# A change to a kernel

A Trainium2 kernel in Tile for eight cores. Each change is traced through the code before it is run; then its result is given, and at the end why.

## The inputs

From the reference program:

~~~python
kernel_name = 'mk_prb_d1_jaxref_r2_cb913a'
_drawn_inputs = setup_float32
def setup_float32(seed: int=0):
    np.random.seed(seed)
    _w = jnp.asarray
    def _L0_attn_setup():
        import jax, jax.numpy as jnp
        import numpy as np
        D_EMB = 512
        D_ATTN = 512
        NUM_HEADS = 16
        HEAD_DIM = D_ATTN // NUM_HEADS
        SEQ = 1024
        BS = 2
        key = jax.random.key(0)
        ks = jax.random.split(key, 6)
        s = 1.0 / np.sqrt(D_EMB)
        return {'x': jax.random.normal(ks[0], (BS, SEQ, D_EMB), dtype=jnp.float32), 'W_q': jax.random.uniform(ks[1], (D_ATTN, D_EMB), jnp.float32, -s, s), 'W_k': jax.random.uniform(ks[2], (D_ATTN, D_EMB), jnp.float32, -s, s), 'W_v': jax.random.uniform(ks[3], (D_ATTN, D_EMB), jnp.float32, -s, s), 'W_o': jax.random.uniform(ks[4], (D_ATTN, D_ATTN), jnp.float32, -s, s), 'b_o': jax.random.uniform(ks[5], (D_ATTN,), jnp.float32, -s, s)}
    _L0_attn_in = _L0_attn_setup()
    def _L0_ffn_setup():
        import jax, jax.numpy as jnp
        import numpy as np
        DIM = 512
        def _reference_tuple_inner(x, W_r, W_k, W_v, mu_r, mu_k):
            B, T, C = x.shape
            x_prev = jnp.concatenate([jnp.zeros((B, 1, C), x.dtype), x[:, :-1, :]], axis=1)
            xr = mu_r * x + (1.0 - mu_r) * x_prev
            xk = mu_k * x + (1.0 - mu_k) * x_prev
            r = jax.nn.sigmoid(jnp.einsum('btc,dc->btd', xr, W_r))
            k = jnp.einsum('btc,dc->btd', xk, W_k)
            k_act = jnp.square(jax.nn.relu(k))
            out = r * jnp.einsum('btc,dc->btd', k_act, W_v)
            new_state = x[:, -1, :]
            return (out, new_state)
        key = jax.random.key(0)
        ks = jax.random.split(key, 6)
        B, T, C = (8, 1024, DIM)
        x = jax.random.normal(ks[0], (B, T, C), dtype=jnp.float32)
        s = 1.0 / np.sqrt(C)
        W_r = jax.random.uniform(ks[1], (C, C), jnp.float32, -s, s)
        W_k = jax.random.uniform(ks[2], (C, C), jnp.float32, -s, s)
        W_v = jax.random.uniform(ks[3], (C, C), jnp.float32, -s, s)
        mu_r = jax.random.uniform(ks[4], (C,), jnp.float32)
        mu_k = jax.random.uniform(ks[5], (C,), jnp.float32)
        return {'x': x, 'W_r': W_r, 'W_k': W_k, 'W_v': W_v, 'mu_r': mu_r, 'mu_k': mu_k}
    _L0_ffn_in = _L0_ffn_setup()
    _d = {'L0_attn_x': _L0_attn_in['x'], 'L0_attn_W_q': _L0_attn_in['W_q'], 'L0_attn_W_k': _L0_attn_in['W_k'], 'L0_attn_W_v': _L0_attn_in['W_v'], 'L0_attn_W_o': _L0_attn_in['W_o'], 'L0_attn_b_o': _L0_attn_in['b_o'], 'L0_ffn_W_r': _L0_ffn_in['W_r'], 'L0_ffn_W_k': _L0_ffn_in['W_k'], 'L0_ffn_W_v': _L0_ffn_in['W_v'], 'L0_ffn_mu_r': _L0_ffn_in['mu_r'], 'L0_ffn_mu_k': _L0_ffn_in['mu_k']}
    _x0 = _d['L0_attn_x']
    _d['L0_attn_x'] = jax.random.normal(jax.random.fold_in(jax.random.key(0), 1), (4, 2048, 512), dtype=_x0.dtype)
    del _x0
    return _d
def setup_float32(seed=0):
    import zlib
    import numpy as np
    out = dict(_drawn_inputs(seed))
    spreads = {}
    factors = {'L0_attn_W_q': 6.755, 'L0_attn_W_k': 6.449, 'L0_ffn_W_r': 3.158, 'L0_ffn_mu_r': 6.455}
    for name, (base, spread) in spreads.items():
        noise = np.random.default_rng([zlib.crc32(name.encode()), seed]).standard_normal(out[name].shape)
        drawn = base * np.exp(spread * noise) if base else spread * noise
        out[name] = jnp.asarray(drawn.astype(out[name].dtype))
    for name, factor in factors.items():
        out[name] = (out[name] * factor).astype(out[name].dtype)
    return out
def setup_inputs():
    return {k: jnp.asarray(v).astype(jnp.bfloat16) for k, v in setup_float32(0).items()}
~~~

## The kernel

This version passes the check below. Parts that the changes do not touch are left out, as marked.

~~~python
import types
import numpy as np
import ml_dtypes
import concourse.bass as bass
from concourse import mybir
from concourse.libnrt import PhysicalAddress, get_dma_mask_from_physical, logical_to_physical_core_id
from concourse.kernels.custom_comms.operand import DstId, remote_transfer
BF = mybir.dt.bfloat16
F32 = mybir.dt.float32
I32 = mybir.dt.int32
OP = mybir.AluOpType
ACTF = mybir.ActivationFunctionType
# ... lines 13 to 18 left out
def exact_path(tc, ins, outs, ident_d):
    nc = tc.nc
    xf = ins["L0_attn_x"][:, :, :].rearrange("b t c -> (b t) c")
    of = outs[0][:, :, :].rearrange("b t c -> (b t) c")
    names = {"Q": "L0_attn_W_q", "K": "L0_attn_W_k", "V": "L0_attn_W_v", "O": "L0_attn_W_o", "r": "L0_ffn_W_r", "k": "L0_ffn_W_k", "v": "L0_ffn_W_v"}
    with tc.sbuf_pool(name="fb", bufs=1) as fb, tc.sbuf_pool(name="fw", bufs=2) as fw, tc.psum_pool(name="fs", bufs=1) as fs, tc.psum_pool(name="fm", bufs=2) as fm, tc.psum_pool(name="fc", bufs=2) as fc:
        ident = fb.tile([128, 128], BF, name="f_id")
        nc.sync.dma_start(out=ident[:], in_=ident_d[:, :])
        WT = {}
        for n in names:
            w = fw.tile([128, 4, 512], BF, name="f_w", tag="f_w")
            nc.sync.dma_start(out=w[:], in_=ins[names[n]][:, :].rearrange("(n p) c -> p n c", p=128))
            WT[n] = fb.tile([128, 4, 512], BF, name="f_wt" + n)
            for k in range(4):
                m = fm.tile([128, 512], BF, name="f_m", tag="f_m")
                for a in range(4):
                    nc.tensor.transpose(m[:, a * 128:(a + 1) * 128], w[:, a, k * 128:(k + 1) * 128], ident[:])
                nc.vector.tensor_copy(WT[n][:, k, :], m[:])
        mask = fb.tile([128, 4096], BF, name="f_mask")
        nc.gpsimd.memset(mask[:], 0.0)
        nc.gpsimd.affine_select(mask[:], mask[:], [[-1, 4096]], OP.is_ge, -1e9, base=2048, channel_multiplier=1)
        bo = fb.tile([128, 512], BF, name="f_bo")
        nc.sync.dma_start(out=bo[:], in_=ins["L0_attn_b_o"][:].unsqueeze(0).to_broadcast([128, 512]))
        mu = fb.tile([128, 2, 4], BF, name="f_mu")
        for i, n in enumerate(["L0_ffn_mu_r", "L0_ffn_mu_k"]):
            nc.sync.dma_start(out=mu[:, i, :], in_=ins[n][:].rearrange("(n p) -> p n", p=128))
        om = fb.tile([128, 2, 4], F32, name="f_om")
        nc.vector.tensor_scalar(om[:], mu[:], -1.0, 1.0, OP.mult, OP.add)
        xnT = fb.tile([128, 4, 2049], BF, name="f_xnT")
        nc.gpsimd.memset(xnT[:, :, 0:1], 0.0)
        QK = [fb.tile([128, 4, 2048], BF, name=f"f_qk{i}") for i in range(2)]
        V = fb.tile([128, 16, 512], BF, name="f_V")
        with tc.For_i(0, 4, 1) as b:
            for t in range(16):
                x = fw.tile([128, 512], BF, name="f_x", tag="f_x")
                nc.sync.dma_start(out=x[:], in_=xf[bass.ds(b * 2048 + t * 128, 128), :])
# ... lines 55 to 70 left out
                m = fm.tile([128, 4, 128], BF, name="f_m", tag="f_m")
                for k in range(4):
                    nc.tensor.transpose(m[:, k, :], xn[:, k * 128:(k + 1) * 128], ident[:])
                nc.vector.tensor_copy(xnT[:, :, 1 + t * 128:129 + t * 128], m[:])
            for i, n in enumerate("QK"):
                for g in range(4):
                    for c in range(4):
                        m = fm.tile([128, 512], F32, name="f_m", tag="f_m")
                        for k in range(4):
                            nc.tensor.matmul(m[:], lhsT=WT[n][:, k, g * 128:(g + 1) * 128], rhs=xnT[:, k, 1 + c * 512:513 + c * 512], start=k == 0, stop=k == 3)
                        nc.vector.tensor_copy(QK[i][:, g, c * 512:(c + 1) * 512], m[:])
            for t in range(16):
                m = fm.tile([128, 512], F32, name="f_m", tag="f_m")
                for k in range(4):
                    nc.tensor.matmul(m[:], lhsT=xnT[:, k, 1 + t * 128:129 + t * 128], rhs=WT["V"][:, k, :], start=k == 0, stop=k == 3)
                nc.vector.tensor_copy(V[:, t, :], m[:])
            with tc.For_i(0, 16, 1) as qt:
                x = fw.tile([128, 512], BF, name="f_x", tag="f_x")
                nc.sync.dma_start(out=x[:], in_=xf[bass.ds(b * 2048 + qt * 128, 128), :])
                qs = fb.tile([128, 4, 128], BF, name="f_qs")
                nc.vector.tensor_copy(qs[:], QK[0][:, :, bass.ds(qt * 128, 128)])
                xs = fb.tile([128, 4, 129], BF, name="f_xs")
                nc.vector.tensor_copy(xs[:], xnT[:, :, bass.ds(qt * 128, 129)])
                mk = fb.tile([128, 2048], BF, name="f_mk")
                nc.vector.tensor_copy(mk[:], mask[:, bass.ds(2048 - qt * 128, 2048)])
                ctx = fb.tile([128, 512], BF, name="f_ctx")
                for h in range(16):
# ... lines 98 to 101 left out
                    sm = fb.tile([128, 2048], F32, name="f_sm", tag="f_sm")
# ... lines 103 to 106 left out
                    P = fb.tile([128, 2048], BF, name="f_P", tag="f_P")
# ... lines 108 to 110 left out
                    PT = fb.tile([128, 16, 128], BF, name="f_PT", tag="f_PT")
                    for j in range(4):
                        m = fm.tile([128, 4, 128], BF, name="f_m", tag="f_m")
                        for i in range(4):
                            nc.tensor.transpose(m[:, i, :], P[:, (4 * j + i) * 128:(4 * j + i + 1) * 128], ident[:])
                        nc.vector.tensor_copy(PT[:, 4 * j:4 * j + 4, :], m[:])
                    cc = fc.tile([128, 32], F32, name="f_c", tag="f_c")
                    for t in range(16):
                        nc.tensor.matmul(cc[:], lhsT=PT[:, t, :], rhs=V[:, t, h * 32:(h + 1) * 32], start=t == 0, stop=t == 15)
                    nc.vector.tensor_scalar(ctx[:, h * 32:(h + 1) * 32], cc[:], l[:, 0:1], None, OP.mult)
                d = fb.tile([128, 4, 128], BF, name="f_d")
                nc.vector.tensor_tensor(d[:], xs[:, :, 0:128], xs[:, :, 1:129], OP.subtract)
                xx = [fb.tile([128, 4, 128], BF, name=f"f_xx{i}") for i in range(2)]
                for i in range(2):
                    for k in range(4):
                        nc.vector.scalar_tensor_tensor(xx[i][:, k, :], d[:, k, :], om[:, i, k:k + 1], xs[:, k, 1:129], OP.mult, OP.add)
                m = fm.tile([128, 512], F32, name="f_m", tag="f_m")
                for k in range(4):
                    nc.tensor.matmul(m[:], lhsT=xx[0][:, k, :], rhs=WT["r"][:, k, :], start=k == 0, stop=k == 3)
                th = fb.tile([128, 512], F32, name="f_th")
                nc.scalar.activation(th[:], m[:], ACTF.Tanh, scale=0.5)
                ka = fb.tile([128, 4, 128], BF, name="f_ka")
                kr = fb.tile([128, 128], BF, name="f_kr")
                for a in range(4):
                    m = fm.tile([128, 128], F32, name="f_m", tag="f_m")
                    for k in range(4):
                        nc.tensor.matmul(m[:], lhsT=WT["k"][:, k, a * 128:(a + 1) * 128], rhs=xx[1][:, k, :], start=k == 0, stop=k == 3)
                    nc.vector.tensor_scalar(kr[:], m[:], float(np.sqrt(0.5)), 0.0, OP.mult, OP.max)
                    nc.vector.tensor_tensor(ka[:, a, :], kr[:], kr[:], OP.mult)
                m = fm.tile([128, 512], F32, name="f_m", tag="f_m")
                for k in range(4):
                    nc.tensor.matmul(m[:], lhsT=ka[:, k, :], rhs=WT["v"][:, k, :], start=k == 0, stop=k == 3)
# ... lines 143 to 145 left out
                m = fm.tile([128, 4, 128], BF, name="f_m", tag="f_m")
                for k in range(4):
                    nc.tensor.transpose(m[:, k, :], ctx[:, k * 128:(k + 1) * 128], ident[:])
                ct = fb.tile([128, 4, 128], BF, name="f_ct")
                nc.vector.tensor_copy(ct[:], m[:])
                m = fm.tile([128, 512], F32, name="f_m", tag="f_m")
                for k in range(4):
                    nc.tensor.matmul(m[:], lhsT=ct[:, k, :], rhs=WT["O"][:, k, :], start=k == 0, stop=k == 3)
                o = fw.tile([128, 512], BF, name="f_o", tag="f_o")
                nc.vector.tensor_tensor(o[:], th[:], m[:], OP.add)
                nc.sync.dma_start(out=of[bass.ds(b * 2048 + qt * 128, 128), :], in_=o[:])
def kernel(tc, ins, outs):
    nc = tc.nc
    x, out = ins["L0_attn_x"], outs[0]
    xf = x[:, :, :].rearrange("b t c -> (b t) c")
    of = out[:, :, :].rearrange("b t c -> (b t) c")
    pid = nc.sync.partition_id()
    b0 = (pid // 2) * 2048
    half = pid % 2
# ... lines 165 to 172 left out
    mm_d = nc.inline_tensor(mm, name="mm_d")
    tm = np.where(np.arange(128)[:, None] > np.arange(128)[None, :], -1e9, 0.0).astype(ml_dtypes.bfloat16)
    hm = np.zeros((128, 2, 2, 128), ml_dtypes.bfloat16)
    for r in range(128):
        for z in range(2):
            hm[r, 0, z, z * 64 + r % 64] = 1.0
            hm[r, 1, z, :] = tm[z * 64 + r % 64]
    hm_d = nc.inline_tensor(hm, name="hm_d")
    blocks = [(512, 512), (1024, 512), (0, 512), (1536, 256), (1792, 256)]
    import contextlib
    keep = contextlib.ExitStack()
    okp = keep.enter_context(tc.sbuf_pool(name="okp", bufs=1))
    ok = okp.tile([128, 1], I32, name="ok")
    with contextlib.ExitStack() as st:
# ... lines 187 to 193 stand in the diff
        def T(shape, dt, name):
            return sb.tile(shape, dt, name=name)
        ET = mybir.EngineType
        ident = T([128, 128], BF, "ident")
        kmask = T([128, 2], F32, "kmask")
        hmask = T([128, 2, 2, 128], BF, "hmask")
        cmask = T([128, 512], F32, "cmask")
        xnT = T([128, 4, 2052], BF, "xnT")
        QT = T([128, 2, 2048], BF, "QT")
# ... lines 203 to 209 stand in the diff
        xb = T([128, 8, 512], BF, "xb")
        lall = T([128, 5, 4, 4, 2], F32, "lall")
        crow = T([128, 4, 512], BF, "crow")
        ones = T([128, 128], BF, "ones")
        zer = T([128, 512], BF, "zer")
        one = T([128, 1], BF, "one")
        fine = T([128, 5, 4, 4, 2], F32, "fine")
        okm = T([128, 1], BF, "okm")
        okn = T([128, 1], BF, "okn")
        LO, HI = slice(0, 64), slice(64, 128)
        ROW = [LO, HI]
        xin = {c: wk.tile([128, 4, 512], BF, name=f"xin{c}", tag="xin") for c in (1, 0, 2, 3)}
        wnat = {}
        def wload(n, name, eng, own=None):
            if own is not None:
                w = wn.tile([128, 2, 512], BF, name="wn" + n, tag="wn")
                src = ins[name][bass.ds(own * 256, 256), :]
            else:
                w = wn.tile([128, 4, 512], BF, name="wn" + n, tag="wn")
                src = ins[name][:, :]
            eng.dma_start(out=w[:], in_=src.rearrange("(n p) c -> p n c", p=128))
            wnat[n] = w
        apid = nc.scalar.partition_id()
        ahalf = apid % 2
        xr4 = lambda c: xf[bass.ds(b0 + c * 512, 512), :].rearrange("(n p) c -> p n c", p=128)
# ... lines 235 to 238 left out
        nc.scalar.dma_start(out=ident[:], in_=ident_d[:, :])
        wload("Q", "L0_attn_W_q", nc.scalar, ahalf)
        wload("K", "L0_attn_W_k", nc.scalar, ahalf)
        nc.sync.dma_start(out=xin[0][:], in_=xr4(0))
        wload("V", "L0_attn_W_v", nc.sync, half)
        nc.gpsimd.dma_start(out=kmask[:], in_=km_d[:, :])
        nc.gpsimd.memset(V[:, :, :, 32:33], 1.0)
        nc.gpsimd.memset(xnT[:, :, 0:2], 0.0)
# ... lines 247 to 252 left out
        def load_late():
            for c in (2, 3):
                nc.sync.dma_start(out=xin[c][:], in_=xr4(c))
            for i, name in enumerate(["L0_ffn_mu_r", "L0_ffn_mu_k"]):
                nc.sync.dma_start(out=mur[:, i, :], in_=ins[name][:].rearrange("(n p) -> p n", p=128))
            nc.sync.dma_start(out=bo[:], in_=ins["L0_attn_b_o"][:].unsqueeze(0).to_broadcast([128, 512]))
            for t, (q0, n) in zip(xoff, blocks):
                nc.sync.dma_start(out=xb[:, t:t + n // 256, :], in_=xf[bass.ds(b0 + half * (n // 2) + q0, n // 2), :].rearrange("(n p) c -> p n c", p=128))
        post = []
        def misc(shape, dt=F32):
            return ps_m.tile(shape, dt, name="misc", tag="misc")
        def evac(o, i, eng=None):
            if eng == "act":
                nc.scalar.copy(out=o, in_=i)
            elif eng == "post":
                post.append(lambda: nc.scalar.copy(out=o, in_=i))
            else:
                nc.vector.tensor_copy(o, i)
        def mm(z, o, lhsT, rhs, start, stop):
            nc.tensor.matmul(o, lhsT=lhsT, rhs=rhs, start=start, stop=stop, skip_group_check=True, tile_position=(64 * z, 0))
        def big(o, lhsT, rhs, start, stop):
            nc.tensor.matmul(o, lhsT=lhsT, rhs=rhs, start=start, stop=stop, skip_group_check=True)
        def wt_units(n, eng=None):
            cols = wcols(n)
            step = 1024 // cols
            def u(k0):
                m = misc([128, step, cols], BF)
                for kk in range(step):
                    for a in range(cols // 128):
# ... lines 282 to 287 stand in the diff
            xn = wk.tile([128, 4, 512], BF, name="xn", tag="xn")
            def stats(t):
                s6 = wk.tile([128, 6], F32, name="s6", tag="s6")
                nc.vector.bn_stats(s6[:], xin[c][:, t, :])
                nc.vector.bn_aggr(mv[:, t, :], s6[:])
            def rstd():
                v = wk.tile([128, 4], F32, name="v", tag="rv")
                y = wk.tile([128, 4], F32, name="y", tag="ry")
                a = wk.tile([128, 4], F32, name="a", tag="ra")
                nc.vector.tensor_scalar(v[:], mv[:, :, 1], 1e-5, None, OP.add)
                yi, vi = y[:].bitcast(I32), v[:].bitcast(I32)
                nc.vector.tensor_scalar(yi, vi, 1, None, OP.logical_shift_right)
                nc.vector.tensor_scalar(yi, yi, -1, 0x5F3759DF, OP.mult, OP.add)
                for it in range(2):
                    nc.vector.tensor_tensor(a[:], y[:], y[:], OP.mult)
                    nc.vector.scalar_tensor_tensor(a[:], a[:], -0.5, v[:], OP.mult, OP.mult)
                    o = rs if it == 1 else y
# ... lines 305 to 318 stand in the diff
                for k in range(4):
                    big(m[:], WT[n][:, k, g * 128:(g + 1) * 128], xnT[:, k, p0:p0 + 512], k == 0, k == 3)
                sl = slice(c * 512, c * 512 + 512)
                if n == "Q":
                    evac(QT[:, g, sl], m[:], eng)
                else:
                    kt = wk.tile([128, 512], BF, name="kt", tag="kt")
                    evac(kt[:], m[:], "act" if eng == "act" else None)
                    for v in range(2):
                        nc.vector.tensor_scalar(KV2[v][:, g, sl], kt[:], kmask[:, v:v + 1], None, OP.mult)
            def vproj(t2, eng=eng):
                m = misc([128, 2, 8, 32])
                for tt in range(2):
                    p0 = 2 + c * 512 + (2 * t2 + tt) * 128
                    for k in range(4):
                        big(m[:, tt].rearrange("p h d -> p (h d)"), xnT[:, k, p0:p0 + 128], WT["V"][:, k, :], tt == 0 and k == 0, k == 3)
                evac(V[:, 4 * c + 2 * t2:4 * c + 2 * t2 + 2, :, 0:32], m[:], eng)
            return types.SimpleNamespace(stats=stats, rstd=rstd, norm=norm, tr=tr, proj=proj, v=vproj)
        def max_units():
            us = []
            cn = wn.tile([128, 4, 4, 128], BF, name="cn", tag="wn")
            cm = wk.tile([128, 4, 4, 2], F32, name="cm", tag="cm", bufs=1)
            us.append(lambda: nc.gpsimd.memset(cn[:], 0.0))
            for p in range(4):
                g, v = p // 2, p % 2
                for qts in ((0, 2), (1,), (3,)):
                    def u(p=p, g=g, v=v, qts=qts):
                        b = [misc([128, 512]) for _ in range(2)]
                        o = 0
                        for qt in qts:
                            nk = (qt + 1) * 128
                            for z in range(2):
                                mm(z, b[z][:, o:o + nk], QT[ROW[z], g, qt * 128:qt * 128 + 128], KV2[v][ROW[z], g, 0:nk], o == 0, True)
                            o += nk
                        for z in range(2):
                            o = 0
                            for qt in qts:
                                nk = (qt + 1) * 128
                                j = wk.tile([128, 512], BF, name="j", tag="junk", bufs=1)
                                nc.vector.tensor_tensor_reduce(j[:, 0:nk], b[z][:, o:o + nk], cmask[:, 512 - nk:512], 1.0, -3e38, OP.add, OP.max, accum_out=cm[:, p, qt, z:z + 1])
                                o += nk
                    us.append(u)
            def u2(p0):
                for p in (p0, p0 + 1):
                    nc.vector.tensor_scalar(cn[:, p, :, 0:65:64], cm[:, p, :, :], -1.0, None, OP.mult)
                m = misc([128, 2, 4, 128], BF)
                for p in range(2):
                    for qt in range(4):
                        nc.tensor.transpose(m[:, p, qt, :], cn[:, p0 + p, qt, :], ident[:])
                evac(crow[:, p0:p0 + 2, :], m[:].rearrange("q p t r -> q p (t r)"))
# ... lines 369 to 372 left out
        def ffn_units(bi):
            q0, n = blocks[bi]
            no = n // 2
            nt = no // 128
            xo = wk.tile([128, 4, 260], BF, name="xo", tag="xo")
            d = wk.tile([128, 4, 256], BF, name="d", tag="d", bufs=1)
            xx = [wk.tile([128, 4, 256], BF, name=f"xx{i}", tag=f"xx{i}") for i in range(2)]
            ka = wk.tile([128, 4, 256], BF, name="ka", tag="ka")
            th = wk.tile([128, 2, 512], F32, name="th", tag="th", bufs=1)
            Ft = wk.tile([128, 2, 512], BF, name="Ft", tag="Ft", bufs=4)
            F_t[bi] = Ft
            def load():
                nc.sync.dma_start(out=xo[:, :, 0:no + 1], in_=xnT[:, :, bass.ds(half * no + (q0 + 1), no + 1)])
            def diff(k):
                nc.gpsimd.tensor_tensor(d[:, k, 0:no], xo[:, k, 0:no], xo[:, k, 1:no + 1], OP.subtract)
            def mix(i, k):
                nc.vector.tensor_scalar(xx[i][:, k, 0:no], d[:, k, 0:no], omu[:, i, k:k + 1], None, OP.mult)
                nc.gpsimd.tensor_tensor(xx[i][:, k, 0:no], xx[i][:, k, 0:no], xo[:, k, 1:no + 1], OP.add)
            def bias(t, h):
                sl = slice(256 * h, 256 * h + 256)
                nc.gpsimd.tensor_tensor(xb[:, xoff[bi] + t, sl], xb[:, xoff[bi] + t, sl], bo[:, sl], OP.add)
# ... lines 394 to 400 stand in the diff
                m = misc([128, na, no])
# ... lines 402 to 415 stand in the diff
            return types.SimpleNamespace(load=load, diff=diff, mix=mix, bias=bias, r=rproj, k=kproj, v=vproj, nt=nt, nk=4 * no // 512)
        def consts():
            nc.vector.tensor_scalar(omu[:], mur[:], -1.0, 1.0, OP.mult, OP.add)
        CT = [wk.tile([128, 2, 2, n // 2], BF, name=f"ct{i}", tag="ct") for i, (q0, n) in enumerate(blocks)]
        CX = [T([128, 2, 2, n // 2], BF, f"cx{i}") for i, (q0, n) in enumerate(blocks)]
        wide = lambda i: 514 if i == 4 else 512
# ... lines 422 to 429 stand in the diff
                    me = arm.logical % 8
                    ts = []
                    for h in range(2):
                        pd = (ps & ~1) | h
                        sel = bits(get_dma_mask_from_physical(ps, pd))
                        sel = sel[:8] if h == 0 else sel[-8:]
                        ts.append(remote_transfer(dst_ids=[DstId(rid=arm.pa.rid, pnc=PhysicalAddress.from_phys(pd).pnc)], dma_engine_mask=sum(1 << e for e in sel), remote_sem=sx[bi].sem, src=CT[bi][:, h], dst=CX[bi][:, me % 2]))
                    cc.remote_dma_fused(ts)
                cc.wait_inc(sx[bi], 16, acquire=[CX[bi][:]], expected_ns=1500)
            def gather(bi):
                q0, n = blocks[bi]
                for arm in tc.SwitchCoreId([mybir.EngineType.Pool, mybir.EngineType.SP], n=512):
                    ps = arm.pa.phys
                    me = arm.logical % 8
                    pd = logical_to_physical_core_id(arm.logical - me, arm.node_id_4, trn_type="TRN2")
                    sel = bits(get_dma_mask_from_physical(ps, pd))[:8]
                    cc.remote_dma(OG[bi][:, me, :, :], OO[bi][:], remote_sem=sg[bi], pid=PhysicalAddress.from_phys(pd).pnc, routing_id=arm.pa.rid, dma_engine_mask=sum(1 << e for e in sel))
                    if me == 0:
                        cc.wait_inc(sg[bi], 64, acquire=[OG[bi][:, :, :, :]])
                        ov = of.rearrange("(b r) c -> b r c", b=4)[:, q0:q0 + n, :].rearrange("b (h t p) c -> p b h t c", h=2, p=128)
                        for b in range(4):
                            nc.sync.dma_start(out=ov[:, b], in_=OG[bi][:, 2 * b:2 * b + 2, :, 0:512])
            ctxs = {}
            def ctr(bi):
                q0, n = blocks[bi]
                nq, no = n // 128, n // 2
                ctx = ctxs[bi]
                m = misc([128, 2, 2, no], BF)
                for e in range(nq):
                    for g in range(2):
                        hf, off = divmod(e * 128, no)
                        nc.tensor.transpose(m[:, hf, g, off:off + 128], ctx[:, e, g * 128:(g + 1) * 128], ident[:])
                evac(CT[bi][:], m[:])
                exch(bi)
# ... lines 464 to 470 stand in the diff
            end = {}
            units = []
            LAT = 130.0
            def add(name, fn, deps=(), pe=1052.0, mode=128, chain=(), nb=1, pre=0.0):
                units.append(types.SimpleNamespace(name=name, fn=fn, deps=list(deps), pe=pe, mode=mode, chain=list(chain), nb=nb, pre=pre))
            def ready(u):
                return max([0.0] + [end[d] + l for d, l in u.deps]) if all(d in end for d, l in u.deps) else 1e18
            def issue(u):
                t0 = ck["pe"]
                u.fn()
                units.remove(u)
                t = ready(u)
                if u.pre:
# ... lines 484 to 491 left out
                for e, d in u.chain:
# ... lines 493 to 496 left out
                end[u.name] = t + LAT
                return ck["pe"] - t0
            def pick(only=None):
                for u in [u for u in units if not u.pe]:
                    e = u.chain[0][0] if u.chain else None
# ... lines 502 to 514 left out
            def force(names):
                any(n not in end for n in names) and print('DBGF', round(ck['pe']/1000,1), [n for n in names if n not in end])
                only = set(names)
                for u in reversed(units):
                    if u.name in only:
                        only.update(d for d, l in u.deps)
                while any(n not in end for n in names):
                    u = pick(only)
                    if u:
                        issue(u)
                    else:
                        ck["pe"] += 100.0
                    flush()
# ... lines 528 to 530 left out
            def make_steps(bi):
                q0, n = blocks[bi]
                nkt = (q0 + n) // 128
                order = list(range(q0 // 128, nkt)) + list(range(q0 // 128))
# ... lines 535 to 537 left out
            S, acc, Pt, tS, tP = {}, {}, {}, {}, {}
            sfree, accf = [0.0, 0.0], [0.0]
            def geo(st):
                q0, n = blocks[st[0]]
                tiles = []
                for j, kt in enumerate(st[2]):
# ... lines 544 to 548 left out
            def sstep(st):
# ... lines 550 to 553 left out
                m = ps_s.tile([128, 2, 512], F32, name="S", tag="S")
                S[st] = m
                t = max(ck["pe"], sfree.pop(0))
                for a, (i, lo, cb, dia) in enumerate(tiles):
# ... lines 558 to 572 left out
            def expstep(st):
# ... lines 574 to 578 left out
                nc.scalar.activation(P[:, :, lo0:hi0], S.pop(st)[:, :, lo0:hi0], ACTF.Exp, bias=(0.0 if exact else -SHIFT), scale=SCALE)
# ... lines 580 to 593 left out
            def pvstep(st):
# ... lines 595 to 605 left out
                for a, (i, lo, cb, dia) in enumerate(tiles):
# ... lines 607 to 611 left out
                if last:
                    t1 = wk.tile([128, 4, 2, 33], F32, name="t1", tag="t1")
                    t2 = wk.tile([128, 4, 2, 33], F32, name="t2", tag="t2")
                    rl = wk.tile([128, 4, 2], F32, name="rl", tag="rl")
                    nc.vector.tensor_copy(t1[:, 0:nq], acc[p][1][:, 0:nq])
                    nc.vector.tensor_tensor(t2[:, 0:nq], acc[p][0][:, 0:nq], t1[:, 0:nq], OP.add)
                    nc.vector.tensor_scalar(lall[:, bi, p, 0:nq, :], t2[:, 0:nq, :, 32], 1e-37, None, OP.max)
                    nc.vector.reciprocal(rl[:, 0:nq], lall[:, bi, p, 0:nq, :])
                    for hh in range(2):
                        h = 4 * g + v + 2 * hh
                        nc.vector.tensor_tensor(ctx[:, 0:nq, h * 32:h * 32 + 32], t2[:, 0:nq, hh, 0:32], rl[:, 0:nq, hh:hh + 1].to_broadcast([128, nq, 32]), OP.mult)
# ... lines 623 to 625 left out
                    if p == 3:
                        end[f"ctx{bi}"] = ck["dve"] + LAT
                ck["pe"] = t
            def spin(n):
                b = misc([128, 512])
                for _ in range(n):
                    big(b[:, 0:256], zer[:, 0:128], zer[:, 0:256], True, True)
            with tc.manual_schedule(engines={ET.PE, ET.Activation, ET.DVE}):
                spin(18)
                p1 = prep_units(1, "act")
                p0 = prep_units(0, 'post')
                for t in range(4):
                    p1.stats(t)
                for n in "QK":
                    for u in wt_units(n, "act"):
                        u()
                p1.rstd()
                spin(5)
                for t2 in range(2):
# ... lines 645 to 651 stand in the diff
                p0.rstd()
                p1.proj("K", 0)
                for t in range(4):
                    p0.norm(t)
                for u in wt_units("V", "act"):
# ... lines 657 to 662 stand in the diff
                def add_ln(c, pu, dep=()):
                    for t in range(4):
                        add(f"s{c}{t}", lambda t=t: pu.stats(t), dep, pe=0.0, chain=[("dve", 750.0)])
                    add(f"rs{c}", pu.rstd, [(f"s{c}{t}", 0) for t in range(4)], pe=0.0, chain=[("dve", 1700.0)])
                    for t in range(4):
                        add(f"n{c}{t}", lambda t=t: pu.norm(t), [(f"rs{c}", 0)], pe=0.0, chain=[("dve", 323.0)])
                def add_tr(c, pu):
                    for t2 in range(2):
                        add(f"tr{c}{t2}", lambda t2=t2: pu.tr(t2), [(f"n{c}{2 * t2}", 0), (f"n{c}{2 * t2 + 1}", 0)], pe=856.0, chain=[("dve", 670.0)])
                def add_p(c, pu, what):
# ... lines 673 to 682 stand in the diff
                    q0 = blocks[bi][0]
                    c = q0 // 512
                    old = [(f"fr{prevf[0]}0", 0), (f"fk{prevf[0]}0", 0)] if prevf[0] is not None else []
                    prevf[0] = bi
                    add(f"fl{bi}", f.load, [(f"tr{c}1", 2000)] + ([(f"tr{c - 1}1", 2000)] if c and q0 % 512 == 0 else []) + old + dep, pe=0.0)
                    for k in range(4):
                        add(f"fd{bi}{k}", lambda k=k: f.diff(k), [(f"fl{bi}", 3000)], pe=0.0, chain=[("pool", 623.0)])
                    for i in range(2):
                        for k in range(4):
                            add(f"f{'mn'[i]}{bi}{k}", lambda i=i, k=k: f.mix(i, k), [(f"fd{bi}{k}", 0), ("consts", 0)], pe=0.0, chain=[("dve", 196.0), ("pool", 623.0)])
                    for t in range(f.nt):
                        for h in range(2):
                            add(f"fb{bi}{t}{h}", lambda t=t, h=h: f.bias(t, h), [(f"fn{bi}{k}", 0) for k in range(4)], pe=0.0, chain=[("pool", 623.0)])
# ... lines 696 to 716 stand in the diff
                add_ln(2, p2)
                add("mx0", mx[0], pe=0.0, chain=[("pool", 1000.0)])
                add("Q1b", lambda: p1.proj("Q", 1, "post"), chain=[("act", 478.0)])
                add("K1b", lambda: p1.proj("K", 1, "post"), chain=[("dve", 598.0), ("dve", 526.0)])
                add_p(0, p0, "K1")
# ... lines 722 to 733 stand in the diff
                        add_p(0, p0, "Q1")
# ... lines 735 to 741 stand in the diff
                add_o(0)
                add("mx14", mx[14], [(f"mx{k}", 0) for k in range(7, 13)], pe=856.0, chain=[("dve", 598.0)], pre=250.0)
                add_tr(3, p3)
                f1 = add_fl(1)
                add_ctr(1)
                add_p(3, p3, "K0 Q0 V0 V1")
                add_f(1, f1)
                add_o(1)
                add_p(3, p3, "K1 Q1")
                f2 = add_fl(2)
                add_ctr(2)
                add_f(2, f2)
                add_o(2)
                f3 = add_fl(3)
                add_ctr(3)
                add_f(3, f3)
# ... lines 758 to 764 stand in the diff
                    bi, p, i, first, last = st
                    if bi == 0 and i[0] < 4:
                        force(["K00"])
                    elif p == 2 and first:
                        force({0: ["Q1b", "K1b", "K10"], 1: ["K12", "Q12"], 2: ["mx14"], 3: ["K13", "Q13"], 4: []}[bi])
                    elif p == 0 and first and bi:
                        force(need[bi])
                pend = []
                hold = [0]
# ... lines 774 to 780 stand in the diff
                p1.v(1, "post")
                since = 0.0
                for k, st in enumerate(allst):
                    if k + 1 < len(allst):
                        before(allst[k + 1])
                    since += expstep(st)
                    if st[3]: print('DBG', st, {k:round(v/1000,1) for k,v in ck.items()}, [u.name for u in units][:8])
                    flush()
                    pend.append(st)
                    nxt = allst[k + 1] if k + 1 < len(allst) else None
                    if nxt and sfree[0] <= ck["pe"] + 50.0:
                        sstep(nxt)
                        nxt = None
                    for _ in range(2):
# ... lines 795 to 809 left out
                force([u.name for u in units])
                ctr(4)
# ... lines 812 to 815 left out
                oproj(4, 0)
                gather(4)
                nc.vector.tensor_reduce(okn[:], OG[4][:, :, 0, 512], mybir.AxisListType.X, OP.min)
                m = misc([128, 512])
                big(m[0:1, 0:1], okn[:], one[:], True, True)
                nc.vector.tensor_copy(ok[0:1, 0:1], m[0:1, 0:1])
    good = nc.values_load(ok[0:1, 0:1], min_val=0, max_val=128)
    with tc.If(good < 128):
        exact_path(tc, ins, outs, ident_d)
    keep.close()
~~~

## The check

Each version is built for the chip and then run in the instruction-level simulator with its race detector on. The run must end, and the outputs must be finite and agree with the reference within bounds. A version can fail by a data race, a semaphore race, a deadlock, NaN or inf, wrong values, a read of memory that it has not written, or a refusal by the build. The simulator fills memory that was never written with NaN and refuses most reads of bytes that still belong to an earlier tile. Tile gives a tile its slot at its first write; tiles of one tag take their slots in the order in which the code first writes them, while other ready work may be reordered; a deadlock over slots is found when the kernel is built. The race detector takes semaphore waits and drains, with what follows from them, as order. Queue order serves between TensorE's matmuls and transposes, except in the row-tile case below; on another engine it does not order a compute instruction's write after an earlier compute instruction's read, whatever the distance. It also counts as data races, when nothing orders them, two engines on one PSUM bank and 32-partition quadrant, reads included; two matmuls from different row tiles of one tiling mode into one bank and quadrant; and two Pool instructions in which different Q7 cores both read or both write the same 16 partitions, the cores being counted from each operand's start partition. A wait on an engine's compute instruction covers its earlier compute instructions. Most reads of SBUF or PSUM bytes last written under another tensor's name are refused, padding included.

## Change 1, to the kernel above

~~~diff
--- before.py
+++ after.py
@@ -187,7 +187,7 @@
         sb = st.enter_context(tc.sbuf_pool(name="sb", bufs=1))
         wk = st.enter_context(tc.sbuf_pool(name="wk", bufs=2))
         pp = st.enter_context(tc.sbuf_pool(name="pp", bufs=6))
-        wn = st.enter_context(tc.sbuf_pool(name="wn", bufs=3))
+        wn = st.enter_context(tc.sbuf_pool(name="wn", bufs=2))
         ps_s = st.enter_context(tc.psum_pool(name="ps_s", bufs=2))
         ps_a = st.enter_context(tc.psum_pool(name="ps_a", bufs=1))
         ps_m = st.enter_context(tc.psum_pool(name="ps_m", bufs=2))
@@ -203,7 +203,12 @@
         KV2 = [T([128, 2, 2048], BF, "KA"), T([128, 2, 2048], BF, "KB")]
         V = T([128, 16, 8, 33], BF, "V")
         wcols = lambda n: 512 if n in "orkv" else 256
-        WT = {n: T([128, 4, wcols(n)], BF, "wt" + n) for n in "QKVorkv"}
+        WT = {n: T([128, 4, wcols(n)], BF, "wt" + n) for n in "QKV"}
+        wmine = T([128, 4, 2, 128], BF, "wmine")
+        wall = T([128, 8, 4, 2, 128], BF, "wall")
+        SH = {"r": 0, "k": 1, "v": 2, "o": 3}
+        def wrow(n, k):
+            return wall[:, (k // 2)::2, SH[n], k % 2, :]
         mur = T([128, 2, 4], BF, "mu")
         omu = T([128, 2, 4], F32, "omu")
         bo = T([128, 512], BF, "bo")
@@ -282,6 +287,20 @@
                         nc.tensor.transpose(m[:, kk, a * 128:(a + 1) * 128], wnat[n][:, a, (k0 + kk) * 128:(k0 + kk + 1) * 128], ident[:])
                 evac(WT[n][:, k0:k0 + step, :], m[:], eng)
             return [lambda k0=k0: u(k0) for k0 in range(0, 4, step)]
+        def wload_shared():
+            w = wn.tile([128, 4, 256], BF, name="wns", tag="wn")
+            for i, name in enumerate(["L0_ffn_W_r", "L0_ffn_W_k", "L0_ffn_W_v", "L0_attn_W_o"]):
+                nc.sync.dma_start(out=w[:, i, :], in_=ins[name][bass.ds((pid // 2) * 128, 128), bass.ds(half * 256, 256)])
+            wnat["shared"] = w
+        def wt_shared():
+            m = misc([128, 4, 2, 128], BF)
+            for i in range(4):
+                for k in range(2):
+                    nc.tensor.transpose(m[:, i, k, :], wnat["shared"][:, i, k * 128:(k + 1) * 128], ident[:])
+            evac(wmine[:], m[:])
+            f = lambda t, q: t[:].rearrange(q)
+            cc.remote_dma_broadcast_einops(f(wall, "p r n k c -> p r (n k c)"), f(wmine, "p n k c -> p (n k c)"), remote_sem=sw, repeat="R p f -> S p R f")
+            cc.wait_inc(sw, 16, acquire=[wall[:]], expected_ns=8000)
         def prep_units(c, eng=None):
             mv = wk.tile([128, 4, 2], F32, name="mv", tag="mv")
             rs = wk.tile([128, 4], F32, name="rs", tag="rs")
@@ -305,14 +324,13 @@
                     nc.vector.scalar_tensor_tensor(o[:], a[:], 1.5, y[:], OP.add, OP.mult)
             def norm(t):
                 nc.vector.tensor_scalar(xn[:, t, :], xin[c][:, t, :], mv[:, t, 0:1], rs[:, t:t + 1], OP.subtract, OP.mult)
-            def tr(t2, engs=(None, None)):
+            def tr(t2):
                 m = misc([128, 4, 256], BF)
                 for k in range(4):
                     for tt in range(2):
                         nc.tensor.transpose(m[:, k, tt * 128:(tt + 1) * 128], xn[:, 2 * t2 + tt, k * 128:(k + 1) * 128], ident[:])
                 p0 = 2 + c * 512 + t2 * 256
-                for h, e in enumerate(engs):
-                    evac(xnT[:, 2 * h:2 * h + 2, p0:p0 + 256], m[:, 2 * h:2 * h + 2], e)
+                evac(xnT[:, :, p0:p0 + 256], m[:])
             def proj(n, g, eng=eng):
                 m = misc([128, 512])
                 p0 = 2 + c * 512
@@ -394,7 +412,7 @@
             def rproj(t):
                 m = misc([128, 512])
                 for k in range(4):
-                    big(m[:], xx[0][:, k, t * 128:(t + 1) * 128], WT["r"][:, k, :], k == 0, k == 3)
+                    big(m[:].rearrange("p (a c) -> p a c", a=4), xx[0][:, k, t * 128:(t + 1) * 128], wrow("r", k), k == 0, k == 3)
                 post.append(lambda: nc.scalar.activation(th[:, t, :], m[:], ACTF.Tanh, scale=0.5))
             def kproj(h):
                 na = 512 // no
@@ -402,14 +420,14 @@
                 for aa in range(na):
                     a = na * h + aa
                     for k in range(4):
-                        big(m[:, aa, :], WT["k"][:, k, a * 128:(a + 1) * 128], xx[1][:, k, 0:no], aa == 0 and k == 0, k == 3)
+                        big(m[:, aa, :], wall[:, 2 * a + k // 2, SH["k"], k % 2, :], xx[1][:, k, 0:no], aa == 0 and k == 0, k == 3)
                 kr = wk.tile([128, 4, 256], BF, name="kr", tag="kr")
                 nc.vector.tensor_scalar(kr[:, 0:na, 0:no], m[:], float(np.sqrt(0.5)), 0.0, OP.mult, OP.max)
                 nc.vector.tensor_tensor(ka[:, na * h:na * h + na, 0:no], kr[:, 0:na, 0:no], kr[:, 0:na, 0:no], OP.mult)
             def vproj(t):
                 m = misc([128, 512])
                 for k in range(4):
-                    big(m[:], ka[:, k, t * 128:(t + 1) * 128], WT["v"][:, k, :], k == 0, k == 3)
+                    big(m[:].rearrange("p (a c) -> p a c", a=4), ka[:, k, t * 128:(t + 1) * 128], wrow("v", k), k == 0, k == 3)
                 nc.vector.scalar_tensor_tensor(th[:, t, :], th[:, t, :], 1.0, m[:], OP.add, OP.mult)
                 for h in range(2):
                     nc.gpsimd.tensor_tensor(Ft[:, t, 256 * h:256 * h + 256], th[:, t, 256 * h:256 * h + 256], xb[:, xoff[bi] + t, 256 * h:256 * h + 256], OP.add)
@@ -422,8 +440,8 @@
         OO = [wk.tile([128, n // 256, wide(i)], BF, name=f"oo{i}", tag="oo") for i, (q0, n) in enumerate(blocks)]
         OG = [nc.dram_tensor(f"og{i}", [128, 8, n // 256, 512], BF) if i < 3 else T([128, 8, n // 256, wide(i)], BF, f"og{i}") for i, (q0, n) in enumerate(blocks)]
         nc.gpsimd.memset(OG[4][:, :, :, 512:514], 1.0)
-        with tc.collective(replica_groups=[list(range(8))], shared_outs=[t[:] for t in CX] + [t[:, :, :, :] for t in OG], sems=10) as cc:
-            sx, sg = cc.sems[:5], cc.sems[5:]
+        with tc.collective(replica_groups=[list(range(8))], shared_outs=[wall[:]] + [t[:] for t in CX] + [t[:, :, :, :] for t in OG], sems=11) as cc:
+            sx, sg, sw = cc.sems[:5], cc.sems[5:10], cc.sems[10]
             def exch(bi):
                 for arm in tc.SwitchCoreId([mybir.EngineType.Pool], n=512):
                     ps = arm.pa.phys
@@ -464,7 +482,7 @@
             def oproj(bi, t):
                 m = misc([128, 512])
                 for k in range(4):
-                    big(m[:], CX[bi][:, k // 2, k % 2, t * 128:(t + 1) * 128], WT["o"][:, k, :], k == 0, k == 3)
+                    big(m[:].rearrange("p (a c) -> p a c", a=4), CX[bi][:, k // 2, k % 2, t * 128:(t + 1) * 128], wrow("o", k), k == 0, k == 3)
                 nc.vector.tensor_tensor(OO[bi][:, t, 0:512], m[:], F_t[bi][:, t, :], OP.add)
             ck = dict(pe=0.0, act=0.0, dve=0.0, pool=0.0)
             banks = [0.0, 0.0]
@@ -645,7 +663,7 @@
                     p1.norm(2 * t2)
                     p1.norm(2 * t2 + 1)
                     p0.stats(t2)
-                    p1.tr(t2, (None, "act"))
+                    p1.tr(t2)
                 p0.stats(2)
                 p0.stats(3)
                 p1.proj("Q", 0)
@@ -657,6 +675,8 @@
                     u()
             with tc.manual_schedule(engines={ET.PE, ET.Activation, ET.DVE, ET.Pool}):
                 load_late()
+                wload_shared()
+                end["Ls"] = 0.0
                 end.update({"n00": 0.0, "n02": 0.0, "n01": 0.0, "tr10": 0.0})
                 end["n03"] = 500.0
                 end["tr11"] = 0.0
@@ -673,10 +693,6 @@
                     for w in what.split():
                         fn = (lambda w=w: pu.v(int(w[1]))) if w[0] == "V" else (lambda w=w: pu.proj(w[0], int(w[1])))
                         add(f"{w}{c}", fn, [(f"tr{c}0", 0), (f"tr{c}1", 0)], chain=[("dve", 598.0), ("dve", 526.0)] if w[0] == "K" else [("act", 478.0)])
-                def add_w(n, name, dep):
-                    add(f"L{n}", lambda: wload(n, name, nc.sync), dep, pe=0.0)
-                    for k, u in enumerate(wt_units(n)):
-                        add(f"w{n}{k}", u, [(f"L{n}", 4000)], pe=856.0, chain=[("dve", 598.0)])
                 prevf = [None]
                 def add_fl(bi, dep=[]):
                     f = ffn_units(bi)
@@ -696,21 +712,22 @@
                     return f
                 def add_f(bi, f):
                     for t in range(f.nt):
-                        add(f"fr{bi}{t}", lambda t=t: f.r(t), [(f"fm{bi}{k}", 0) for k in range(4)] + [("wr0", 0), ("wr1", 0)], chain=[("act", 478.0)])
+                        add(f"fr{bi}{t}", lambda t=t: f.r(t), [(f"fm{bi}{k}", 0) for k in range(4)] + [("ws", 10000)], chain=[("act", 478.0)])
                     for h in range(f.nk):
-                        add(f"fk{bi}{h}", lambda h=h: f.k(h), [(f"fn{bi}{k}", 0) for k in range(4)] + [("wk0", 0), ("wk1", 0)], chain=[("dve", 602.0), ("dve", 335.0)])
+                        add(f"fk{bi}{h}", lambda h=h: f.k(h), [(f"fn{bi}{k}", 0) for k in range(4)] + [("ws", 10000)], chain=[("dve", 602.0), ("dve", 335.0)])
                     for t in range(f.nt):
-                        add(f"fv{bi}{t}", lambda t=t: f.v(t), [(f"fk{bi}{h}", 0) for h in range(f.nk)] + [(f"fr{bi}{t}", 0), (f"fb{bi}{t}0", 0), (f"fb{bi}{t}1", 0), ("wv0", 0), ("wv1", 0)], chain=[("dve", 602.0), ("pool", 1246.0)])
+                        add(f"fv{bi}{t}", lambda t=t: f.v(t), [(f"fk{bi}{h}", 0) for h in range(f.nk)] + [(f"fr{bi}{t}", 0), (f"fb{bi}{t}0", 0), (f"fb{bi}{t}1", 0), ("ws", 10000)], chain=[("dve", 602.0), ("pool", 1246.0)])
                 def add_ctr(bi):
                     add(f"ctr{bi}", lambda: ctr(bi), [(f"ctx{bi}", 0)], pe=856.0 * blocks[bi][1] / 512, chain=[("dve", 598.0)])
                 def add_o(bi):
                     nt = blocks[bi][1] // 256
                     for t in range(nt):
-                        add(f"o{bi}{t}", lambda t=t: oproj(bi, t), [(f"ctr{bi}", 5500), (f"fv{bi}{t}", 0), ("wo0", 0), ("wo1", 0)], chain=[("dve", 602.0)])
+                        add(f"o{bi}{t}", lambda t=t: oproj(bi, t), [(f"ctr{bi}", 5500), (f"fv{bi}{t}", 0), ("ws", 10000)], chain=[("dve", 602.0)])
                     add(f"g{bi}", lambda: gather(bi), [(f"o{bi}{t}", 0) for t in range(nt)], pe=0.0)
                 mx = max_units()
                 def add_mx(k, dep):
                     add(f"mx{k}", mx[k], [(d, 0) for d in dep], pe=[263.0, 131.0, 263.0][(k - 1) % 3], mode=64, chain=[("dve", [1340.0, 670.0, 1204.0][(k - 1) % 3])], nb=2)
+                add("ws", wt_shared, [("Ls", 3500)], pe=856.0, chain=[("dve", 598.0)])
                 add_tr(0, p0)
                 add_p(0, p0, "K0 V0 V1")
                 p2 = prep_units(2, "post")
@@ -722,12 +739,9 @@
                 add_tr(2, p2)
                 add_p(2, p2, "K0 Q0 V0 V1 K1 Q1")
                 add("consts", consts, [("V12", 0)], pe=0.0, chain=[("dve", 80.0)])
-                add_w("r", "L0_ffn_W_r", [("V10", 4000)])
-                add_w("k", "L0_ffn_W_k", [("V10", 6000)])
                 f0 = add_fl(0, [("V12", 0)])
                 add_ctr(0)
                 add_p(0, p0, "Q0")
-                add_w("v", "L0_ffn_W_v", [("wr0", 0), ("wr1", 0)])
                 for k in range(1, 7):
                     add_mx(k, ("Q00", "K00"))
                     if k == 2:
@@ -735,7 +749,6 @@
                 p3 = prep_units(3)
                 add_ln(3, p3, [("Q10", 0)])
                 add("mx13", mx[13], [(f"mx{k}", 0) for k in range(7)], pe=856.0, chain=[("dve", 598.0)], pre=250.0)
-                add_w("o", "L0_attn_W_o", [("wk0", 0), ("wk1", 0)])
                 add_f(0, f0)
                 for k in range(7, 13):
                     add_mx(k, ("Q10", "K10"))
@@ -758,7 +771,7 @@
                 add_o(3)
                 f4 = add_fl(4)
                 add_f(4, f4)
-                need = {1: ["Q02", "K02", "V12"], 2: ["mx13", "ctr0"], 3: ["K03", "Q03", "V13", "ctr1"], 4: ["ctr2"]}
+                need = {1: ["Q02", "K02", "V02", "V12"], 2: ["mx13", "ctr0"], 3: ["K03", "Q03", "V03", "V13", "ctr1"], 4: ["ctr2"]}
                 allst = [s for b in range(5) for s in make_steps(b)]
                 EVERY = [900.0, 900.0, 1500.0, 1400.0, 1400.0]
                 def before(st):
@@ -774,7 +787,7 @@
                 def pv_one():
                     st = pend.pop(0)
                     if st[0] == 0 and st[2][0] < 4:
-                        force(["V10"])
+                        force(["V00", "V10"])
                     pvstep(st)
                 sstep(allst[0])
                 p1.v(0, "post")
~~~

### Trace

1. Hunks in order.
- `wn` goes from 3 to 2 buffers.
- `WT` keeps only Q, K, V. New `wmine` is [128,4,2,128] and `wall` is [128,8,4,2,128], with index map `SH` and view `wrow`.
- `wload_shared` puts four DMAs into one `wn` tile. `wt_shared` does 8 transposes into one `misc` tile, evacuates to `wmine`, broadcasts to `wall`, and waits on `sw` for 16.
- `tr` becomes one DVE evacuation instead of two.
- `rproj`, `kproj`, `vproj` and `oproj` read `wall`.
- The collective gets `wall` in `shared_outs` and 11 semaphores, with `sg = cc.sems[5:10]`, `sw = cc.sems[10]`.
- `p1.tr(t2)` loses its "act" half. `load_late()` is followed by `wload_shared()` and `end["Ls"]`.
- `add_w` and its four calls go. Dependencies on `wr*`, `wk*`, `wv*`, `wo*` become `("ws", 10000)`, and unit `ws` is added.
- `need` gains V02 and V03; `pv_one` forces V00 as well.

2. `wn` slots. First writes in code order: Q and K (scalar queue), V (sync), shared (sync), cn (Pool, `mx0`). With two slots Q and K take both, and V waits for Q's release. Can V's load wait on something behind it? Q's release needs only the transposes of `wt_units("Q", "act")`, which read Q and `ident`, both loaded on the scalar queue. `xin[0]` is written to sync before V. The first manual block fixes PE, Activation and DVE, and V's DMA is on none of them. PE reaches Q's transposes, then K's, then V's, so V's load fires after Q's and before its own readers. The source of `xin[1]` is in lines left out (235 to 238), ahead of the V load. No cycle shows.

3. The next two `wn` tiles. Shared takes K's slot, released after K's transposes in the first block. `cn` takes V's slot, released by `for u in wt_units("V", "act")`, also in the first block. `cn`'s memset sits on the manually ordered Pool queue, but the slot it waits for is released by PE work of the earlier block. `cn` is the last `wn` tile, so nothing later needs shared's slot.

4. Space per partition. Removed: four `WT` tiles of 4·512·2 = 4096 B, 16384 B in all, and one `wn` slot of 4096 B. Added: `wall` 8·4·2·128·2 = 16384 B and `wmine` 2048 B. The net is −2048 B, so SBUF use falls. The largest `wn` tile still fits: shared is 4·256·2 = 2048 B, `cn` 4096 B.

5. What a core contributes. Rows `(pid // 2) * 128`, columns `half * 256`. Core 5 takes rows 256..383 and columns 256..511. `pid` and `half` are sync registers and the DMA is on `nc.sync`. The four DMAs fill `w[:, 0..3, :]` completely. The transposes read `[:, i, 0:128]` and `[:, i, 128:256]`; output `m[:, i, k, :]` has partition = input channel within chunk 2·half+k, free = output row within block pid//2. `m` is BF, 4·2·128·2 = 2048 B, exactly one bank. Each transpose writes 128 contiguous 2-byte elements from a 4-byte boundary; the Trainium skill states that such pairs land at their own addresses. They clear bits, but nothing accumulates there.

6. Do the views rebuild the old weights? Old `WT[n][:, k, d]` is W[d, k·128+p]. `wrow(n, k)` takes ranks k//2, k//2+2, k//2+4, k//2+6, chunk k%2.
- k=0: ranks 0,2,4,6, chunk 0, columns 0..127, row blocks 0..3.
- k=2: ranks 1,3,5,7, chunk 0, columns 256..383.
- k=3: the same ranks, chunk 1, columns 384..511.
The shape is [128,4,128]. The output `m[:].rearrange("p (a c) -> p a c", a=4)` matches it and stays in one bank. `kproj` for a=1, k=3 uses rank 2+1=3: row block 1, columns 384..511, as required. `SH` follows the load order r, k, v, o. All four consumers agree with the old contents, if the broadcast places source R at index R. `"R p f -> S p R f"` says that: the output is [p, R, 1024], the input [p, 1024], flattened in the same (n k c) order on both sides.

7. The semaphore count. Is 16 all of it? Existing uses: `exch` waits 16 with two senders of 8 DMA engines each; `gather` waits 64 with eight senders of 8 engines each. So each participating engine adds one at a destination. Eight senders, each splitting 16 engines over eight destinations, give 2 each, 16 in total, and 16 then means all data landed. How the broadcast call divides its engines is inside a callee not printed, so this stays the least certain point; the arithmetic is consistent with the two printed uses. `sw` has one wait and one use, and slices [:5], [5:10], [10] are disjoint within 11.

8. Ordering around `wall`. Writers are remote DMAs only; no memset or local engine write precedes them. Readers are matmuls in `fr`, `fk`, `fv`, `o`. `cc.wait_inc(sw, 16, acquire=[wall[:]])` is traced inside `wt_shared`, and every reader unit depends on `ws`, so the acquire precedes all of them in code. `wmine` is written once, before the broadcast reads it, and never rewritten. `wall` is in `shared_outs`, as the other remotely written tiles are, and sits in `sb` with one buffer and its own name.

9. Could cores block each other? All cores run one order; the broadcast is traced before its wait, so no core's send depends on its own receive. `ws` depends on `Ls` only and needs no exchange. If Pool holds the wait it stalls until all eight send, and the data of each send needs only local loads, transposes and the evacuation to `wmine`.

10. Scheduling names. `add_w` and all its calls are gone, and every dependency naming its units was replaced. `ws` is added before any `force`, and the last one, `force([u.name for u in units])`, names it if it is still left. V00, V02 and V03 exist through `add_p(0, ... "K0 V0 V1")`, `add_p(2, ... "V0 V1 ...")` and `add_p(3, ... "K0 Q0 V0 V1")`. Forcing them earlier brings V tiles before the PV step. The removed L units' waits existed only for these weights. Lines 502 to 514 are left out.

11. `tr`: the DVE copy covers [128,4,256] BF, the same bytes as the two halves did. Dropping Activation there leaves one engine reading the bank, with no new bank overlap.

12. Weighing. No printed line breaks the change. The riskiest new access is the matmul reads of `wall` after remote writes, closed by `cc.wait_inc(sw, 16, acquire=[wall[:]], ...)`, whose 16 fits two engines from each of eight senders. Next is V's load on two `wn` slots, closed by its queue lying outside the manual engines and by Q's transposes not needing it. The change is expected to pass; a miscount on `sw` would be the likeliest surprise.

Verdict before the run: it passes the check (chance of passing: 77 in 100).

### Result

The version passed the check.

## Why change 1 passed

A near version read memory that it had not written, or went out of bounds:

~~~text
concourse.bass_interp.WorkerFailure: Worker process crashed during simulation: 1 (exit code 1), 2 (exit code 1), 3 (exit code 1), 4 (exit code 1), 5 (exit code 1), 6 (exit code 1), 7 (exit code 1), 8 (exit code 1)
Worker 1 raised RuntimeError: Attempt to read data for sbuf tensor V_129 (id: 15) accessed memory that's partially uninitialized
(The other workers' errors are in this exception's `raised`, and on stderr.)
~~~

From that version to this one:

~~~diff
--- before.py
+++ after.py
@@ -772,5 +772,5 @@
                 f4 = add_fl(4)
                 add_f(4, f4)
-                need = {1: ["Q02", "K02", "V12"], 2: ["mx13", "ctr0"], 3: ["K03", "Q03", "V13", "ctr1"], 4: ["ctr2"]}
+                need = {1: ["Q02", "K02", "V02", "V12"], 2: ["mx13", "ctr0"], 3: ["K03", "Q03", "V03", "V13", "ctr1"], 4: ["ctr2"]}
                 allst = [s for b in range(5) for s in make_steps(b)]
                 EVERY = [900.0, 900.0, 1500.0, 1400.0, 1400.0]
@@ -788,5 +788,5 @@
                     st = pend.pop(0)
                     if st[0] == 0 and st[2][0] < 4:
-                        force(["V10"])
+                        force(["V00", "V10"])
                     pvstep(st)
                 sstep(allst[0])
~~~

It holds because every block's attention reads V only after both halves of each chunk are issued: chunk 1's directly, by `p1.v(0, "post")` and `p1.v(1, "post")`, and those of chunks 0, 2 and 3 at the latest by `force`. `vproj` writes two tiles at `V[:, 4 * c + 2 * t2:4 * c + 2 * t2 + 2, :, 0:32]`, so V00 fills tiles 0 and 1 and V10 fills tiles 2 and 3; chunks 2 and 3 split likewise.

The two units depend only on `tr{c}0` and `tr{c}1`, not on each other. `force` issues the names it is given and their dependencies, so forcing V10 alone leaves V00 free to be still pending. The near version did that with `force(["V10"])`, and its `need` held V12 and V13 without V02 and V03. It then read `V_129` partly uninitialized: the memset wrote only column 32. The message names neither the reading matmul nor which of V's tiles it read, so which of V00, V02 and V03 was late is not shown; a PV matmul is the likely reader.

`force(["V00", "V10"])` and the added V02 and V03 close it. The rule, from the code, is that a forced name covers its listed dependencies only. The passing kernel had the short lists too. Presumably its clock model had picked V00, V02 and V03 by then; the picking lines are left out. Replacing the weight units by `ws` presumably changed that schedule.

The new `wall` is safe as well: each sender of this repeat broadcast adds 2, so eight give the 16 of `cc.wait_inc(sw, 16, acquire=[wall[:]], ...)`, and this core's later reads and writes of `wall` wait for it.

The trace in hindsight. Step 10 came nearest to the deciding place: it noted that V00, V02 and V03 exist and that forcing them "brings V tiles before the PV step". It did not ask whether V10 alone would pull V00, so the risk the near version hit was closed in effect but not named, and step 12 ranked `wall` first. Step 7 rested on a callee not printed; its 2 × 8 = 16 is the settled count for this push. Step 9's "If Pool holds the wait" does not arise: the default `cc.wait_inc` holds no engine. Steps 2 and 10 left unprinted lines open; the pass settles that this build schedules them without a cycle in the simulator, and shows nothing about a chip (not run).

To carry over. When a change moves units in a clock-driven scheduler like this one, check that each `force` list names every unit writing the tiles about to be read, unless that unit is reached through the dependencies of a named one or was issued before, since a sibling with the same dependencies is not pulled in.
